# A change to a kernel

A Trainium2 kernel in raw Bass. Each change is traced through the code before it is run; then its result is given, and at the end why.

## The inputs

The reference program's inputs, by name, type and shape:

~~~text
x: float32 [6250, 256]
src: int32 [106250]
dst: int32 [106250]
L0_gnn_W1: float32 [256, 256]
L0_gnn_b1: float32 [256]
L0_gnn_W2: float32 [256, 256]
L0_gnn_b2: float32 [256]
L0_mix_W_qkv: float32 [256, 384]
L0_mix_W_out: float32 [128, 256]
L0_mix_b_out: float32 [256]
L0_ffn_W1: float32 [256, 1024]
L0_ffn_b1: float32 [1024]
L0_ffn_Wg: float32 [1024, 8]
L0_ffn_bg: float32 [8]
L0_ffn_Wd: float32 [8, 1024, 256]
L0_ffn_bd: float32 [8, 256]
L1_gnn_W_self: float32 [256, 256]
L1_gnn_W_neigh: float32 [256, 256]
L1_gnn_b: float32 [256]
L1_mix_w_qkv: float32 [256, 768]
L1_mix_b_qkv: float32 [768]
L1_mix_norm_g: float32 [256]
L1_mix_norm_b: float32 [256]
L1_mix_w_fc1: float32 [256, 768]
L1_mix_b_fc1: float32 [768]
L1_mix_w_fc2: float32 [768, 256]
L1_mix_b_fc2: float32 [256]
L1_ffn_sW1: float32 [256, 256]
L1_ffn_sb1: float32 [256]
L1_ffn_sW2: float32 [256, 128]
L1_ffn_sb2: float32 [128]
L1_ffn_sW3: float32 [128, 256]
L1_ffn_sb3: float32 [256]
L1_ffn_eW1: float32 [4, 256, 128]
L1_ffn_eb1: float32 [4, 128]
L1_ffn_eW2: float32 [4, 128, 64]
L1_ffn_eb2: float32 [4, 64]
L1_ffn_eW3: float32 [4, 64, 256]
L1_ffn_eb3: float32 [4, 256]
L1_ffn_gW: float32 [256, 4]
L1_ffn_gb: float32 [4]
~~~

## The kernel

This version passes the check below. Parts that the changes do not touch are left out, as marked.

~~~python
from contextlib import ExitStack
import concourse.bass as bass
from concourse import mybir
F32 = mybir.dt.float32
BF16 = mybir.dt.bfloat16
I32 = mybir.dt.int32
ALU = mybir.AluOpType
ACT = mybir.ActivationFunctionType
AX = mybir.AxisListType
P = 128
N = 6250
D = 256
E = 106250
T = -(-N // P)
LAST = N - (T - 1) * P
CH = -(-E // P)
CHR = 896
KC = CHR // P
PAD_DST = 8191
RING = 16
VIS = -(-(CH + T - 1) // RING) * RING
VC = CHR // P
HID = 1024
NE = 8
HC = HID // P
REG = (T + 1) * P
JUNK = NE * REG
ZERO = JUNK + P
# ... lines 29 to 32 left out
    def __init__(self, eng, sem, per=0):
        self.eng, self.sem, self.per, self.base, self.k = eng, sem, per, 0, 0
    def tile(self, t):
        assert self.k in (0, self.per)
        self.base, self.k = t * self.per, 0
# ... lines 38 to 42 left out
class Step:
    def __init__(self, sem, depth=2):
        self.sem, self.depth = sem, depth
    def after(self, t):
        return self.sem, t + 1 + self.depth
    def room(self, t):
        return self.sem, t + 1
def tiles(eng, *parts, n=T, unroll=2):
# ... lines 51 to 63 left out
def build(nc, A, out):
    with ExitStack() as ctx:
# ... lines 66 to 68 left out
        def sem(name, keep=False):
            s = nc.alloc_semaphore(name=name)
            if not keep:
                stage_sems.append(s)
            return s
# ... lines 74 to 79 left out
        XN = sb("XN", [P, T * D])
        AR = sb("AR", [P, T * D + T * (D + 1)])
        ACC = AR[:, 0:T * D]
        KV = AR[:, T * D:T * (2 * D + 1)].rearrange("p (t c) -> p t c", c=D + 1)
        KVf = AR[:, T * D:T * (2 * D + 1)]
        R = AR[:, T * D:2 * T * D]
        rows = sb("rows", [P, RING * D])
        wreg = sb("wreg", [P, 3600])
        work = sb("work", [P, 2048])
        mring = sb("mring", [P, 4 * P])
        idx_stage = sb("idx_stage", [P, RING], I32)
        src_idx = sb("src_idx", [P, CHR], I32)
        dst_rel = sb("dst_rel", [P, CHR])
        acc_at = sb("acc_at", [1, CHR], I32)
        slot = sb("slot", [1, T], I32)
        ident = sb("ident", [P, P])
        iota = sb("iota", [P, P])
        one = sb("one", [P, 1])
# ... lines 98 to 102 left out
        dinv = sb("dinv", [P, T])
# ... lines 104 to 106 left out
        gates = sb("gates", [P, 2 * T * NE])
        gate = gates[:, 0:T * NE]
        gtmp = gates[:, T * NE:2 * T * NE]
        gsml = sb("gsml", [P, 2 * T])
        ps = [ctx.enter_context(nc.psum_tensor(f"ps{b}", [P, 512], F32)) for b in range(8)]
        table = [dram(f"table{n}", [T * P, D]) for n in range(3)]
        src_pad, dst_pad = dram("src_pad", [CHR, P], I32), dram("dst_pad", [CHR, P], I32)
        at_dram = dram("at_dram", [CHR], I32)
        h_sorted = dram("h_sorted", [ZERO + P, HID])
        y_sorted = dram("y_sorted", [BLK * P, D])
        pos_f = deg
# ... lines 118 to 129 stand in the diff
            return nc.values_load_multi_w_load_instructions(
                ap, engines=(engine,), min_val=0, max_val=most,
                skip_runtime_bounds_check_because="VectorE clamped these offsets to 0..(T-1)*D before they were stored")[1]
# ... lines 133 to 160 left out
        ones = KVf[:, 7000:7000 + P]
# ... lines 162 to 165 left out
        tot, end, first0, last, cnt0, key, _, _ = (work[:, 1024 + 64 * n:1024 + 64 * n + T] for n in range(8))
# ... lines 167 to 169 left out
        with nc.Block() as block:
            s_x, s_e, s_sp, s_cst, s_iota = (sem(n) for n in ("x_in", "e_in", "e_pad", "consts", "iotas"))
            s_ef, s_et, s_hr, s_lo, s_hd, s_ha, s_hi, s_hm = (sem(n) for n in "ef et high_ready one_lo hi_diff hi_abs one_hi hm".split())
            s_ds, s_tot, s_cv, s_vr, s_vf, s_vt = (sem(n) for n in ("ds", "tot", "cv", "vr", "vf", "vt"))
            s_key, s_srt = sem("sort_key"), sem("sorted")
            s_at, s_ad, s_v0, s_lnf, s_xn, s_ve, s_sl = (sem(n) for n in ("at", "ad", "v0", "lnf", "xn0", "ve", "sl"))
# ... lines 176 to 200 left out
            def _(g):
# ... lines 202 to 224 left out
                for k in range(VC):
                    for a, pad in enumerate((src_pad, dst_pad)):
                        g.indirect_dma_start(out=e_i[:, a, k, :], out_offset=None, in_=pad,
                                             in_offset=bass.IndirectOffsetOnAxis(ap=newton[:, k:k + 1].bitcast(I32), axis=0)
# ... lines 229 to 379 left out
        def col(t):
            return bass.ds(t * D, D)
        xrow = [work[:, b * D:(b + 1) * D] for b in range(2)]
        xT = [work[:, (2 + b) * D:(3 + b) * D] for b in range(2)]
        small = work[:, 1024:2048]
        bias_ps = ps[7]
        def load_bias(sp, dst, src, s):
            sp.dma_start(dst, src.partition_broadcast(P)).then_inc(s, 16)
        def start(eng, *steps):
            for step in steps:
                eng.sem_inc(step.sem, step.depth)
        def steps(prefix, names):
            return [Step(sem(prefix + n)) for n in names.split()]
        def to_table(sp, n, h, s_tab):
            with sp.Fori(0, T) as i:
                sp.wait_ge(*h.after(i))
                sp.dma_start(table[n][bass.ds(i * P, P), :], ACC[:, bass.ds(i * D, D)]).then_inc(s_tab, 16)
            sp.wait_ge(s_tab, T * 16)
        w1kv = wreg[:, 0:1024].rearrange("p (c n) -> p c n", c=2)
        kmax = small[:, 0:P]
        with nc.Block() as block:
# ... lines 401 to 403 left out
            def _(sp):
                sp.dma_start(w1kv[:, :, 0:D], A["L0_gnn_W1"].rearrange("(c p) n -> p c n", p=P)).then_inc(s_w, 16)
                sp.dma_start(w1kv[:, :, D:2 * D], A["L0_mix_W_qkv"][:, P:3 * P].rearrange("(c p) n -> p c n", p=P)).then_inc(s_w, 16)
                to_table(sp, 0, h, s_tab)
            @block.gpsimd
            def _(g):
                g.memset(KV[:, :, D:D + 1], 1.0).then_inc(s_one, 1)
            @block.scalar
            def _(a):
                start(a, row, xt)
                def a_row(t, b):
                    a.wait_ge(*tp.room(t))
                    a.copy(xrow[b], XN[:, col(t)]).then_inc(row.sem, 1)
                def a_xt(t, b):
                    a.wait_ge(*tp.after(t))
                    a.wait_ge(*mm.room(t))
                    a.copy(xT[b], ps[b][:, 0:D]).then_inc(xt.sem, 1)
                tiles(a, (a_row, 0), (a_xt, 0))
            @block.tensor
            def _(pe):
                start(pe, tp, mm)
                pe.wait_ge(s_w, 32)
                def p_tp(t, b):
                    pe.wait_ge(*row.after(t))
                    pe.wait_ge(*xt.room(t))
                    pe.transpose(ps[b][:, 0:P], xrow[b][:, 0:P], ident[:, :])
                    pe.transpose(ps[b][:, P:D], xrow[b][:, P:D], ident[:, :]).then_inc(tp.sem, 1)
                def p_mm(t, b):
                    pe.wait_ge(*xt.after(t))
                    for s in (kv, h, mx):
                        pe.wait_ge(*s.room(t))
                    pe.matmul(ps[2 + b][:, :], xT[b][:, 0:P], w1kv[:, 0, :], start=True, stop=False)
                    pe.matmul(ps[2 + b][:, :], xT[b][:, P:D], w1kv[:, 1, :], start=False, stop=True).then_inc(mm.sem, 1)
                tiles(pe, (p_tp, 0), (p_mm, 1))
            @block.vector
            def _(v):
# ... lines 440 to 442 left out
                def v_h(t, b):
                    v.wait_ge(*mm.after(t))
                    v.tensor_scalar(ACC[:, col(t)], ps[2 + b][:, 0:D], dinv[:, bass.ds(t, 1)], None, ALU.mult).then_inc(h.sem, 1)
# ... lines 446 to 456 left out
        g0 = wreg[:, 1024:1536].rearrange("p (c n) -> p c n", c=2)
        w2 = wreg[:, 1536:2048].rearrange("p (c n) -> p c n", c=2)
        wqT, m1 = wreg[:, 2048:2304], wreg[:, 2304:2560]
        cbd, cT = small[:, 4 * P:5 * P], small[:, 5 * P:6 * P]
        with nc.Block() as block:
            sub, ex, cx = steps("c_", "sub ex cx")
            s_w, s_v, s_p, s_a = sem("c_w"), sem("c_v"), sem("c_p"), sem("c_a")
            @block.sync
            def _(sp):
                sp.dma_start(wq, A["L0_mix_W_qkv"][:, 0:P].rearrange("(c p) n -> p c n", p=P)).then_inc(s_w, 16)
                sp.dma_start(wout, A["L0_mix_W_out"]).then_inc(s_w, 16)
                sp.dma_start(w2, A["L0_gnn_W2"].rearrange("(c p) n -> p c n", p=P)).then_inc(s_w, 16)
                sp.wait_ge(s_w, 48)
            @block.scalar
            def _(a):
                start(a, ex)
                def a_ex(t, b):
                    a.wait_ge(*sub.after(t))
                    a.wait_ge(*cx.room(t))
                    a.activation(erow[b], KV[:, bass.ds(t, 1), 0:P].rearrange("p t c -> p (t c)"), ACT.Exp).then_inc(ex.sem, 1)
                tiles(a, (a_ex, 0))
# ... lines 478 to 501 left out
            def _(v):
# ... lines 503 to 511 left out
                tiles(v, (v_sub, 0))
# ... lines 513 to 520 left out
                v.wait_ge(s_p, 5)
                link(v.tensor_copy(cT, ps[4][:, 0:P]))
                v.wait_ge(s_p, 6)
# ... lines 524 to 704 stand in the diff
        bgr, i8 = wreg[:, 3136:3144], wreg[:, 3144:3152]
        ltri = wreg[:, 3152:3152 + P]
        ones = wreg[:, 3280:3280 + P]
# ... lines 708 to 711 left out
        WD = AR[:, WD0:WD0 + NE * HC * D]
        bdtab = AR[:, WD0 + NE * HC * D:WD0 + NE * HC * D + NE * D]
        hr = [AR[:, WD0 + NE * HC * D + b * HID:WD0 + NE * HC * D + (b + 1) * HID] for b in range(3)]
# ... lines 715 to 720 stand in the diff
        s_wd = sem("s_wd")
        gate3 = gate.rearrange("p (t e) -> p t e", e=NE)
# ... lines 723 to 743 stand in the diff
            if k == 0:
                return v.bn_stats(st, x)
            if k == 1:
# ... lines 747 to 763 left out
        s_gr = [sem(f"f_g{u}") for u in range(RING // 2)]
        s_mv, s_av, s_abs, s_hot = (sem("f_" + n) for n in "visit added abs hot".split())
        srow, ftp, fxt, ffm, fhb, fgl, ft8, fht, flg, fsl, fpf, fps = (
            Step(sem("f_" + n), 1) for n in "srow tp xt mm hb gl t8 ht lg sl pf pos".split())
        s_w, s_k, s_kc, s_ns, s_sl, s_ps = (sem("f_" + n) for n in "w k kc norm route place".split())
        s_sc = [sem(f"f_sc{b}") for b in range(3)]
        NS = NORM + 3
        with nc.Block() as block:
            @block.sync
            def _(sp):
                load_bias(sp, b_row, A["L0_gnn_b2"], s_w)
                sp.dma_start(ff1, A["L0_ffn_W1"].rearrange("(c p) n -> p c n", p=P)).then_inc(s_w, 16)
                sp.dma_start(wg, A["L0_ffn_Wg"].rearrange("(k p) n -> p k n", p=P)).then_inc(s_w, 16)
                load_bias(sp, b1row, A["L0_ffn_b1"], s_w)
                load_bias(sp, bgr, A["L0_ffn_bg"], s_w)
                sp.wait_ge(s_w, 5 * 16)
# ... lines 780 to 783 left out
            def _(g):
                g.memset(ltri, 1.0).then_inc(s_k, 1)
                g.memset(ones, 1.0).then_inc(s_k, 1)
                g.memset(valid, 1.0).then_inc(s_k, 1)
                g.memset(junk_row, 0.0).then_inc(s_k, 1)
                g.iota(idx_stage[:, 4:5], pattern=[[0, 1]], base=0, channel_multiplier=1).then_inc(s_k, 1)
                g.iota(idx_stage[:, 8:16], pattern=[[REG, NE]], base=0, channel_multiplier=0).then_inc(s_k, 1)
                g.wait_ge(s_k, 6)
                g.affine_select(out=ltri, in_=ltri, compare_op=ALU.is_gt, fill=0.0, base=0, pattern=[[1, P]],
                                channel_multiplier=-1).then_inc(s_k, 1)
                g.affine_select(out=valid[:, T - 1:T], in_=valid[:, T - 1:T], compare_op=ALU.is_gt, fill=0.0, base=LAST,
                                pattern=[[0, 1]], channel_multiplier=-1).then_inc(s_k, 1)
                def visit(x):
                    u = x % RING
                    if x >= RING and x % 2 == 0:
                        g.wait_ge(s_mv, x + 2 - RING)
                    g.indirect_dma_start(out=rows[:, u * D:(u + 1) * D], out_offset=None, in_=table[1],
# ... lines 801 to 807 stand in the diff
                                             in_=hr[f % 3], in_offset=None).then_inc(s_sc[f % 3], 16)
                turns(0, T + 4, side, visit)
                for b in range(3):
                    g.wait_ge(s_sc[b], 16 * ((T - 1 - b) // 3 + 1))
            @block.scalar
            def _(a):
                start(a, fgl, fht)
                def one_hot(Q):
                    if Q >= 3:
                        a.wait_ge(s_mv, 4 * Q - 8)
                    for k in range(4):
                        a.activation(hot[Q % 3][:, k * P:(k + 1) * P], iota[:, :], ACT.Abs, scale=-1.0,
                                     bias=dst_rel[:, 4 * Q + k:4 * Q + k + 1]).then_inc(s_abs, 1)
                    a.wait_ge(s_abs, 4 * Q + 4)
                    a.activation(hot[Q % 3], hot[Q % 3], ACT.Relu, scale=-1.0, bias=one[:, :]).then_inc(s_hot, 1)
                def visit(x):
                    if x % 4 == 3 and x // 4 + 2 < VIS // 4:
# ... lines 825 to 838 stand in the diff
            @block.tensor
            def _(pe):
                start(pe, ftp, ffm, ft8, flg, fpf)
                pe.wait_ge(s_k, 8)
                def visit(x):
                    Q = x // 4
# ... lines 845 to 894 stand in the diff
                start(v, srow, fxt, fhb, fsl, fps)
                link = Chain(v, s_kc)
                held = {}
# ... lines 898 to 900 left out
                link(v.tensor_scalar(i8, iota[:, 0:NE], -1.0, float(NE), ALU.mult, ALU.add))
# ... lines 902 to 904 left out
                def visit(x):
                    if x % RING == 0:
                        held["cols"] = loads(mybir.EngineType.DVE, acc_at[0:1, x:x + RING], (T - 1) * D)
                    if x % 2 == 1:
                        v.wait_ge(s_mv, x + 1)
                        for y in (x - 1, x):
# ... lines 911 to 917 stand in the diff
                    if k > 0 or s > 0:
                        v.wait_ge(s_ns, NS * s + k)
                    if k == 0:
                        t = tile_of(s)
                        held["x"] = XN[:, bass.ds(t * D, D)]
                        v.wait_ge(s_w, 5 * 16)
                        v.wait_ge(s_av, bound(s + 1) if s < T - 1 else VIS)
                        v.scalar_tensor_tensor(zbuf, ACC[:, bass.ds(t * D, D)], dinv[:, bass.ds(t, 1)], b_row, ALU.mult,
                                               ALU.add).then_inc(s_ns, 1)
                    elif k == 1:
                        v.scalar_tensor_tensor(held["x"], zbuf, 0.0, held["x"], ALU.max, ALU.add).then_inc(s_ns, 1)
                    elif k < NORM + 2:
                        norm(v, k - 2, held["x"], n_stats, n_w).then_inc(s_ns, 1)
                    else:
                        v.wait_ge(*ftp.room(s))
                        v.tensor_scalar(f_row, held["x"], n_w[:, 0:1], n_w[:, 3:4], ALU.subtract, ALU.mult).then_inc(s_ns, 1)
                        v.wait_ge(s_ns, NS * s + NS)
                        v.sem_inc(srow.sem, 1)
                def route(f, k):
                    v.wait_ge(s_sl, 6 * f + k)
                    if k == 0:
                        v.wait_ge(*flg.after(f))
                        v.wait_ge(*fpf.room(f))
                        v.tensor_tensor(l8, ps[7][:, 0:NE], bgr, ALU.add).then_inc(s_sl, 1)
                    if k == 1:
                        v.tensor_copy(gate[:, bass.ds(tile_of(f) * NE, NE)], l8)
# ... lines 944 to 948 left out
                    if k == 4:
                        if f < T - 1:
                            v.tensor_scalar(sel8, key8, km, None, ALU.is_equal).then_inc(s_sl, 1)
                        else:
                            v.tensor_scalar(sel8, key8, km, valid[:, T - 1:T], ALU.is_equal, ALU.mult).then_inc(s_sl, 1)
                    if k == 5:
                        v.tensor_copy(gtmp[:, bass.ds(tile_of(f) * NE, NE)], sel8).then_inc(s_sl, 1)
                        v.wait_ge(s_sl, 6 * f + 6)
                        v.sem_inc(fsl.sem, 1)
                def place(f, k):
                    v.wait_ge(s_ps, 5 * f + k)
                    if k == 0:
                        v.wait_ge(*fpf.after(f))
                        v.tensor_tensor(rnk8, ps[7][:, NE:2 * NE], cnt, ALU.add).then_inc(s_ps, 1)
                    if k == 1:
                        v.scalar_tensor_tensor(key8, rnk8, 1.0, sel8, ALU.mult, ALU.mult, accum_out=posv).then_inc(s_ps, 1)
# ... lines 965 to 971 left out
                    if k == 4:
                        v.tensor_copy(pos_f[:, bass.ds(tile_of(f), 1)], idx_stage[:, f % 3:f % 3 + 1]).then_inc(s_ps, 1)
                        v.wait_ge(s_ps, 5 * f + 5)
                        v.sem_inc(fps.sem, 1)
                def side(i, q):
# ... lines 977 to 1001 stand in the diff
        NG = 4
        zrow = rows[:, 0:HID]
        tail_i = idx_stage[:, 0:NE]
        ecol = small[:, 600:664]
        bt = [ecol[:, 8 * q:8 * q + 8] for q in range(4)]
        bcol = [ecol[:, 32 + q:33 + q] for q in range(8)]
        btab = [rows[0:1, 3 * HID + q * P:3 * HID + q * P + P].bitcast(I32) for q in range(3)]
        with nc.Block() as block:
            s_v, s_a, s_ti, s_z, s_zt, s_bt, s_bp = (sem("g_" + n) for n in "v a ti z zt bt bp".split())
            mxg, sm = gsml[:, 0:T], gsml[:, T:2 * T]
            @block.sync
            def _(sp):
# ... lines 1014 to 1016 left out
                load_bias(sp, bdtab, A["L0_ffn_bd"].rearrange("e n -> (e n)"), s_wd)
                sp.wait_ge(s_z, 1)
# ... lines 1019 to 1021 left out
            def _(g):
                g.memset(zrow, 0.0).then_inc(s_z, 1)
                g.wait_ge(s_z, 1)
                g.wait_ge(s_ti, 1)
                for e in range(NE):
                    g.indirect_dma_start(out=h_sorted, out_offset=bass.IndirectOffsetOnAxis(ap=tail_i[:, e:e + 1], axis=0),
# ... lines 1028 to 1030 left out
            def _(a):
                a.wait_ge(s_a, 1)
                a.activation(gate, gate, ACT.Exp).then_inc(s_a, 1)
            @block.tensor
            def _(pe):
                pe.wait_ge(s_bp, 1)
                for q in range(3):
                    pe.transpose(ps[0][0:1, q * P:(q + 1) * P], bcol[4 + q], ident[:, :]).then_inc(s_bp, 1)
# ... lines 1039 to 1088 left out
        with nc.Block() as block:
# ... lines 1090 to 1094 left out
            def _(sp):
                def s_h(t, b):
                    at = sp.value_load(hoff[0:1, bass.ds(t, 1)], min_val=0, max_val=ZERO)
# ... lines 1098 to 1106 left out
            def _(a):
                start(a, c2)
                def a_c(t, b):
                    a.wait_ge(*t8.after(t))
                    a.wait_ge(*ex.room(t))
                    a.copy(bT[b][:, 512:1024], ps[2 * b + 1][:, :]).then_inc(c2.sem, 1)
                tiles(a, (a_c, 0), n=BLK)
# ... lines 1114 to 1149 left out
        U = AR[:, T * D:]
# ... lines 1151 to 1160 left out
        hot = [U[:, 3840 + 512 * q:3840 + 512 * (q + 1)] for q in range(4)]
# ... lines 1162 to 1165 left out
        f_row, f_xT = U[:, 9728:9984], U[:, 9984:10240]
# ... lines 1167 to 1255 left out
                def p_tp(t, b):
                    pe.wait_ge(*row.after(t))
                    pe.wait_ge(*xt.room(t))
                    pe.transpose(ps[b % 2][:, 0:P], x3[b][:, 0:P], ident[:, :])
                    pe.transpose(ps[b % 2][:, P:D], x3[b][:, P:D], ident[:, :]).then_inc(tp.sem, 1)
# ... lines 1261 to 1327 left out
            def _(g):
                g.memset(ACC, 0.0).then_inc(s_z3, 1)
                g.memset(rows[:, 3072:3328], 0.0).then_inc(s_z3, 1)
                g.memset(nval, float(N)).then_inc(s_z3, 1)
            @block.scalar
            def _(a):
                a.wait_ge(s_v, 13)
                for c in range(2):
                    a.activation(att[:, c, :], att[:, c, :], ACT.Exp, bias=nmx[:, c:c + 1], scale=64.0 ** -0.5).then_inc(s_a, 1)
# ... lines 1337 to 1412 left out
        s_gr = [sem(f"j_g{u}") for u in range(RING // 2)]
        s_mv, s_av, s_abs, s_hota, s_hotv = (sem("j_" + n) for n in "visit added abs hot_a hot_v".split())
        row, tp, xt, gm, w2s, mh, tn, hx, f1, f2, o = (Step(sem("j_" + n), 1) for n in "row tp xt gm w2 mh tn hx f1 f2 o".split())
        s_gl = sem("j_gl")
        srow, ftp, fxt, gt, lg, e1, pr, e2, l1a, l1, r1, l2, wg, wt, wtc, bw, mu, r2, l3, ad = (
            Step(sem("n_" + n), 1) for n in "srow ftp fxt gt lg e1 pr e2 l1a l1 r1 l2 wg wt wtc bw mu r2 l3 ad".split())
# ... lines 1419 to 1437 left out
            def _(g):
                for x in range(VIS):
                    u = x % RING
                    if x >= RING and x % 2 == 0:
                        g.wait_ge(s_mv, x + 2 - RING)
                    g.indirect_dma_start(out=rows[:, u * D:(u + 1) * D], out_offset=None, in_=table[2],
                                         in_offset=bass.IndirectOffsetOnAxis(ap=src_idx[:, x:x + 1], axis=0)).then_inc(s_gr[u // 2], 16)
# ... lines 1445 to 1510 left out
                def visit(x):
                    if x % 8 == 0 and x // 4 + 2 < VIS // 4:
                        one_hot(x // 4 + 2)
# ... lines 1514 to 1621 left out
                def one_hot(Q):
                    if Q >= 4:
                        v.wait_ge(s_mv, 4 * Q - 12)
                    v.tensor_tensor(hot[Q % 4].rearrange("p (k n) -> p k n", n=P), iota[:, :].unsqueeze(1).broadcast_to([P, 4, P]),
                                    dst_rel[:, 4 * Q:4 * Q + 4].unsqueeze(2).broadcast_to([P, 4, P]), ALU.is_equal).then_inc(s_hotv, 1)
# ... lines 1627 to 1638 left out
                def tile_of(t):
                    return loads(mybir.EngineType.DVE, slot[0:1, t:t + 1], T - 1)[0]
# ... lines 1641 to 1781 left out
~~~

## The check

Each version is built for the chip and then run in the instruction-level simulator with its race detector on. The run must end, and the outputs must be finite and agree with the reference within bounds. A version can fail by a data race, a semaphore race, a deadlock, NaN or inf, wrong values, a read of memory that it has not written, or a refusal by the build. The simulator fills memory that was never written with NaN and refuses most reads of bytes that still belong to an earlier tile.

## Change 1, to the kernel above

~~~diff
--- before.py
+++ after.py
@@ -118,12 +118,7 @@
         pos_all = sb("pos_all", [P, T], I32)
         prob = sb("prob", [P, T])
         s_pool0 = sem("s_pool0", keep=True)
-        s_mm = sem("s_mm", keep=True)
-        s_ac = sem("s_ac", keep=True)
-        s_ab = sem("s_ab", keep=True)
-        s_m = sem("s_m", keep=True)
         s_go = sem("s_go", keep=True)
-        s_g = [sem(f"s_g{u}", keep=True) for u in range(RING)]
         def bc(ap, parts=P):
             return ap.partition_broadcast(parts)
         def loads(engine, ap, most):
@@ -524,181 +519,172 @@
                 link(v.tensor_copy(m1, ps[5][:, 0:D]))
                 v.wait_ge(s_p, 8)
                 link(v.tensor_copy(wreg[:, 1024:1536], ps[6][:, :]))
-        def aggregate(phase, tab, sync=None, side=None):
-            mats = (mring[:, :], gates[:, 0:4 * P])
-            base = phase * VIS
-            def of(name, eng):
-                return side[name](eng) if side and name in side else lambda u, work: None
-            def work_of(i):
-                return [i - n if 0 <= i - n < T else None for n in range(4)] if side else [None] * 4
-            with nc.Block() as block:
-                if sync:
-                    block.sync(sync)
-                @block.scalar
-                def _(a):
-                    extra = of("scalar", a)
-                    for q in range(VIS // 4):
-                        extra(4 * q % RING, work_of(4 * q // RING))
-                        m = mats[q % 2]
-                        if base + 4 * q > 4:
-                            a.wait_ge(s_mm, base + 4 * q - 4)
-                        for k in range(4):
-                            a.activation(m[:, k * P:(k + 1) * P], iota[:, :], ACT.Abs, scale=-1.0,
-                                         bias=dst_rel[:, 4 * q + k:4 * q + k + 1]).then_inc(s_ab, 1)
-                        a.wait_ge(s_ab, base + 4 * q + 4)
-                        a.activation(m, m, ACT.Relu, scale=-1.0, bias=one[:, :]).then_inc(s_m, 1)
-                @block.gpsimd
-                def _(g):
-                    for x in range(VIS):
-                        if x % 4 == 0 and base + x >= RING:
-                            g.wait_ge(s_mm, base + x + 4 - RING)
-                            g.sem_inc(s_go, 1)
-                        u = x % RING
-                        g.indirect_dma_start(out=rows[:, u * D:(u + 1) * D], out_offset=None, in_=tab,
-                                             in_offset=bass.IndirectOffsetOnAxis(ap=src_idx[:, x:x + 1], axis=0)
-                                             ).then_inc(s_g[u], 16)
-                @block.tensor
-                def _(pe):
-                    extra = of("tensor", pe)
-                    for x in range(VIS):
-                        u, at = x % RING, base + x
-                        extra(u, work_of(x // RING))
-                        pe.wait_ge(s_g[u], at // RING * 16 + 16)
-                        if u % 4 == 0:
-                            pe.wait_ge(s_m, at // 4 + 1)
-                        if at >= 4:
-                            pe.wait_ge(s_ac, at - 3)
-                        pe.matmul(ps[u % 4][:, 0:D], mats[u // 4 % 2][:, u % 4 * P:(u % 4 + 1) * P], rows[:, u * D:(u + 1) * D],
-                                  start=True, stop=True).then_inc(s_mm, 1)
-                @block.vector
-                def _(v):
-                    extra = of("vector", v)
-                    for x in range(VIS):
-                        u, at = x % RING, base + x
-                        extra(u, work_of(x // RING))
-                        if u == 0:
-                            cols = loads(mybir.EngineType.DVE, acc_at[0:1, x:x + RING], (T - 1) * D)
-                        v.wait_ge(s_mm, at + 1)
-                        if at > 0:
-                            v.wait_ge(s_ac, at)
-                        acc = ACC[:, bass.ds(cols[u], D)]
-                        v.tensor_tensor(acc, acc, ps[u % 4][:, 0:D], ALU.add).then_inc(s_ac, 1)
-                        if u == RING - 1:
-                            extra(RING, work_of(x // RING))
+        QN = 18
+        def bound(i):
+            return 0 if i <= 0 else min(VIS, -(-(VIS - 1) * i // (T - 1))) if i < T - 1 else VIS
+        def turns(first, last, side, visit):
+            for i in range(first, last):
+                x0, x1 = bound(i), bound(i + 1)
+                for q in range(max(x1 - x0, QN)):
+                    if q < QN:
+                        side(i, q)
+                    if x0 + q < x1:
+                        visit(x0 + q)
+                side(i, QN)
+        def has(t):
+            return 0 <= t < T
         b_row, b_row2 = bias_rows[:, 0:D], bias_rows[:, D:2 * D]
-        s_r0 = sem("r_in", keep=True)
         Rt = R.rearrange("p (t d) -> p t d", d=D)
-        def fetch_x(sp):
-            sp.wait_ge(s_z, 1)
-            for q in range(4):
-                sp.dma_start(Rt[:, 12 * q:12 * q + 12, :],
-                             A["x"][12 * q * P:12 * (q + 1) * P, :].rearrange("(t p) d -> p t d", p=P)).then_inc(s_r0, 16)
-            sp.dma_start(Rt[0:LAST, T - 1, :], A["x"][(T - 1) * P:N, :]).then_inc(s_r0, 16)
-            load_bias(sp, b_row, A["L0_gnn_b1"], s_r0)
-            load_bias(sp, b_row2, A["L0_mix_b_out"], s_r0)
-            sp.wait_ge(s_r0, 7 * 16)
-        s_z = sem("r_zero")
+        r_row, r_xT = work[:, 0:D], work[:, 2 * D:3 * D]
+        b_z = gates[:, 512:768]
+        b_x1, b_xT = work[:, D:2 * D], work[:, 3 * D:4 * D]
+        hot = [mring[:, :], gates[:, 0:4 * P], work[:, 1024:1536], work[:, 1536:2048]]
+        s_gr = [sem(f"b_g{u}") for u in range(RING // 2)]
+        s_mv, s_av, s_abs, s_hot = (sem("b_" + n) for n in "visit added abs hot".split())
+        row, tp, xt, gm, rb, r, bz, bx1, bw, btp, bxt, bmm, bh = (
+            Step(sem("b_" + n), 1) for n in "row tp xt gm rb r z x1 w btp bxt mm h".split())
+        s_x, s_tab, s_z = sem("b_x"), sem("b_tab"), sem("b_zero")
+        banks = [0, 1, 2, 3, 5, 6]
+        def pair(x):
+            return ps[banks[x // 2 % len(banks)]][:, x % 2 * D:(x % 2 + 1) * D]
         with nc.Block() as block:
+            @block.sync
+            def _(sp):
+                sp.wait_ge(s_z, 1)
+                for q in range(4):
+                    sp.dma_start(Rt[:, 12 * q:12 * q + 12, :],
+                                 A["x"][12 * q * P:12 * (q + 1) * P, :].rearrange("(t p) d -> p t d", p=P)).then_inc(s_x, 16)
+                sp.dma_start(Rt[0:LAST, T - 1, :], A["x"][(T - 1) * P:N, :]).then_inc(s_x, 16)
+                load_bias(sp, b_row, A["L0_gnn_b1"], s_x)
+                load_bias(sp, b_row2, A["L0_mix_b_out"], s_x)
+                for s in range(T):
+                    sp.wait_ge(*bh.after(s))
+                    t = loads(mybir.EngineType.SP, slot[0:1, s:s + 1], T - 1)[0]
+                    sp.dma_start(table[1][bass.ds(t * P, P), :], ACC[:, bass.ds(t * D, D)]).then_inc(s_tab, 16)
+                sp.wait_ge(s_tab, T * 16)
             @block.gpsimd
             def _(g):
                 g.memset(R[:, (T - 1) * D:T * D], 0.0).then_inc(s_z, 1)
-        r_row, r_xT = xrow[0], xT[0]
-        row, tp, xt, gm, rb, r = [Step(sem("r_" + n), 1) for n in "row tp xt gm rb r".split()]
-        def mix_scalar(a):
-            start(a, row, xt)
-            def side(u, work):
-                t0 = work[0]
-                if u == 0 and t0 is not None:
-                    a.wait_ge(*tp.room(t0))
-                    a.copy(r_row, XN[:, col(t0)]).then_inc(row.sem, 1)
-                if u == 8 and t0 is not None:
-                    a.wait_ge(*tp.after(t0))
-                    a.wait_ge(*gm.room(t0))
-                    a.copy(r_xT, ps[4][:, 0:D]).then_inc(xt.sem, 1)
-            return side
-        def mix_tensor(pe):
-            start(pe, tp, gm)
-            def side(u, work):
-                t0 = work[0]
-                if u == 5 and t0 is not None:
-                    pe.wait_ge(*row.after(t0))
-                    pe.wait_ge(*r.room(t0))
-                    pe.transpose(ps[4][:, 0:P], r_row[:, 0:P], ident[:, :])
-                    pe.transpose(ps[4][:, P:D], r_row[:, P:D], ident[:, :]).then_inc(tp.sem, 1)
-                if u == 13 and t0 is not None:
-                    pe.wait_ge(*xt.after(t0))
-                    for c in range(2):
-                        ins = pe.matmul(ps[4][:, 0:D], r_xT[:, c * P:(c + 1) * P], g0[:, c, :], start=c == 0, stop=c == 1)
-                    ins.then_inc(gm.sem, 1)
-            return side
-        def mix_vector(v):
-            start(v, rb, r)
-            def side(u, work):
-                t0 = work[0]
-                if u == 9 and t0 is not None:
-                    v.wait_ge(s_r0, 7 * 16)
-                    v.tensor_tensor(R[:, col(t0)], R[:, col(t0)], b_row2, ALU.add).then_inc(rb.sem, 1)
-                if u == RING and t0 is not None:
-                    v.wait_ge(*gm.after(t0))
-                    v.wait_ge(*rb.after(t0))
-                    v.tensor_tensor(R[:, col(t0)], R[:, col(t0)], ps[4][:, 0:D], ALU.add).then_inc(r.sem, 1)
-            return side
-        aggregate(0, table[0], fetch_x, side=dict(scalar=mix_scalar, tensor=mix_tensor, vector=mix_vector))
-        x1 = [small[:, b * D:(b + 1) * D] for b in range(2)]
-        with nc.Block() as block:
-            tp, xt, mm, z, w1, h, wr = steps("b_", "tp xt mm z x1 h wr")
-            s_tab, s_b = sem("b_tab"), sem("b_bias")
-            @block.sync
-            def _(sp):
-                to_table(sp, 1, h, s_tab)
-            @block.gpsimd
-            def _(g):
-                start(g, wr)
-                def g_wr(t, b):
-                    g.wait_ge(*w1.after(t))
-                    g.tensor_tensor(XN[:, col(t)], x1[b], R[:, col(t)], ALU.add).then_inc(wr.sem, 1)
-                tiles(g, (g_wr, 0))
+                for x in range(VIS):
+                    u = x % RING
+                    if x >= RING and x % 2 == 0:
+                        g.wait_ge(s_mv, x + 2 - RING)
+                    g.indirect_dma_start(out=rows[:, u * D:(u + 1) * D], out_offset=None, in_=table[0],
+                                         in_offset=bass.IndirectOffsetOnAxis(ap=src_idx[:, x:x + 1], axis=0)).then_inc(s_gr[u // 2], 16)
             @block.scalar
             def _(a):
-                start(a, xt)
-                def a_xt(t, b):
-                    a.wait_ge(*tp.after(t))
-                    a.wait_ge(*mm.room(t))
-                    a.copy(xT[b], ps[b][:, 0:D]).then_inc(xt.sem, 1)
-                tiles(a, (a_xt, 0))
+                start(a, row, xt, bxt)
+                def one_hot(Q):
+                    if Q >= 4:
+                        a.wait_ge(s_mv, 4 * Q - 12)
+                    for k in range(4):
+                        a.activation(hot[Q % 4][:, k * P:(k + 1) * P], iota[:, :], ACT.Abs, scale=-1.0,
+                                     bias=dst_rel[:, 4 * Q + k:4 * Q + k + 1]).then_inc(s_abs, 1)
+                    a.wait_ge(s_abs, 4 * Q + 4)
+                    a.activation(hot[Q % 4], hot[Q % 4], ACT.Relu, scale=-1.0, bias=one[:, :]).then_inc(s_hot, 1)
+                def visit(x):
+                    if x % 4 == 3 and x // 4 + 3 < VIS // 4:
+                        one_hot(x // 4 + 3)
+                def side(i, q):
+                    m, s = i, i - 1
+                    if q == 0 and has(m):
+                        t = loads(mybir.EngineType.Activation, slot[0:1, m:m + 1], T - 1)[0]
+                        a.wait_ge(*tp.room(m))
+                        a.copy(r_row, XN[:, bass.ds(t * D, D)]).then_inc(row.sem, 1)
+                    if q == 7 and has(m):
+                        a.wait_ge(*tp.after(m))
+                        a.wait_ge(*gm.room(m))
+                        a.copy(r_xT, ps[4][:, 0:D]).then_inc(xt.sem, 1)
+                    if q == 9 and has(s):
+                        a.wait_ge(*btp.after(s))
+                        a.wait_ge(*bmm.room(s))
+                        a.copy(b_xT, ps[7][:, 0:D]).then_inc(bxt.sem, 1)
+                for Q in range(3):
+                    one_hot(Q)
+                turns(0, T + 1, side, visit)
             @block.tensor
             def _(pe):
-                start(pe, tp, mm)
-                def p_tp(t, b):
-                    pe.wait_ge(*w1.after(t))
-                    pe.wait_ge(*xt.room(t))
-                    pe.transpose(ps[b][:, 0:P], x1[b][:, 0:P], ident[:, :])
-                    pe.transpose(ps[b][:, P:D], x1[b][:, P:D], ident[:, :]).then_inc(tp.sem, 1)
-                def p_mm(t, b):
-                    pe.wait_ge(*xt.after(t))
-                    pe.wait_ge(*h.room(t))
-                    pe.matmul(ps[2 + b][:, 0:D], xT[b][:, 0:P], w2[:, 0, :], start=True, stop=False)
-                    pe.matmul(ps[2 + b][:, 0:D], xT[b][:, P:D], w2[:, 1, :], start=False, stop=True).then_inc(mm.sem, 1)
-                tiles(pe, (p_tp, 0), (p_mm, 1))
+                start(pe, tp, gm, btp, bmm)
+                def visit(x):
+                    Q = x // 4
+                    if x % 4 == 0:
+                        pe.wait_ge(s_hot, Q + 1)
+                    if x % 2 == 0:
+                        if x >= 2 * len(banks):
+                            pe.wait_ge(s_av, x + 2 - 2 * len(banks))
+                        pe.wait_ge(s_gr[x % RING // 2], x // RING * 32 + 32)
+                    pe.matmul(pair(x), hot[Q % 4][:, x % 4 * P:(x % 4 + 1) * P], rows[:, x % RING * D:(x % RING + 1) * D],
+                              start=True, stop=True).then_inc(s_mv, 1)
+                def side(i, q):
+                    m, s = i, i - 1
+                    if q == 3 and has(m):
+                        pe.wait_ge(*row.after(m))
+                        pe.wait_ge(*r.room(m))
+                        pe.transpose(ps[4][:, 0:P], r_row[:, 0:P], ident[:, :])
+                        pe.transpose(ps[4][:, P:D], r_row[:, P:D], ident[:, :]).then_inc(tp.sem, 1)
+                    if q == 5 and has(s):
+                        pe.wait_ge(*bx1.after(s))
+                        pe.wait_ge(*bh.room(s))
+                        pe.transpose(ps[7][:, 0:P], b_x1[:, 0:P], ident[:, :])
+                        pe.transpose(ps[7][:, P:D], b_x1[:, P:D], ident[:, :]).then_inc(btp.sem, 1)
+                    if q == 11 and has(m):
+                        pe.wait_ge(*xt.after(m))
+                        for c in range(2):
+                            ins = pe.matmul(ps[4][:, D:2 * D], r_xT[:, c * P:(c + 1) * P], g0[:, c, :], start=c == 0, stop=c == 1)
+                        ins.then_inc(gm.sem, 1)
+                    if q == 13 and has(s):
+                        pe.wait_ge(*bxt.after(s))
+                        for c in range(2):
+                            ins = pe.matmul(ps[7][:, D:2 * D], b_xT[:, c * P:(c + 1) * P], w2[:, c, :], start=c == 0, stop=c == 1)
+                        ins.then_inc(bmm.sem, 1)
+                turns(0, T + 1, side, visit)
             @block.vector
             def _(v):
-                start(v, z, w1, h)
-                v.tensor_copy(bias_ps[:, 0:D], b_row).then_inc(s_b, 1)
-                v.wait_ge(s_b, 1)
-                def v_z(t, b):
-                    v.wait_ge(*w1.room(t))
-                    v.scalar_tensor_tensor(ps[4 + b][:, 0:D], ACC[:, col(t)], dinv[:, bass.ds(t, 1)], bias_ps[:, 0:D],
-                                           ALU.mult, ALU.add).then_inc(z.sem, 1)
-                def v_x1(t, b):
-                    v.wait_ge(*z.after(t))
-                    v.wait_ge(*tp.room(t))
-                    v.wait_ge(*wr.room(t))
-                    v.scalar_tensor_tensor(x1[b], ps[4 + b][:, 0:D], 0.0, XN[:, col(t)], ALU.max, ALU.add).then_inc(w1.sem, 1)
-                def v_h(t, b):
-                    v.wait_ge(*mm.after(t))
-                    v.wait_ge(*z.after(t))
-                    v.tensor_scalar(ACC[:, col(t)], ps[2 + b][:, 0:D], dinv[:, bass.ds(t, 1)], None, ALU.mult).then_inc(h.sem, 1)
-                tiles(v, (v_z, 0), (v_x1, 1), (v_h, 3))
+                start(v, rb, r, bz, bx1, bw, bh)
+                held = {}
+                def visit(x):
+                    if x % RING == 0:
+                        held["cols"] = loads(mybir.EngineType.DVE, acc_at[0:1, x:x + RING], (T - 1) * D)
+                    if x % 2 == 1:
+                        v.wait_ge(s_mv, x + 1)
+                        for y in (x - 1, x):
+                            acc = ACC[:, bass.ds(held["cols"][y % RING], D)]
+                            if y > 0:
+                                v.wait_ge(s_av, y)
+                            v.tensor_tensor(acc, acc, pair(y), ALU.add).then_inc(s_av, 1)
+                def tile_of(t):
+                    return loads(mybir.EngineType.DVE, slot[0:1, t:t + 1], T - 1)[0]
+                def side(i, q):
+                    m, s = i, i - 1
+                    if q == 1 and has(s):
+                        held["s"] = tile_of(s)
+                        v.wait_ge(s_x, 7 * 16)
+                        v.wait_ge(s_av, bound(s + 1) if s < T - 1 else VIS)
+                        v.wait_ge(*bx1.after(s - 1))
+                        v.scalar_tensor_tensor(b_z, ACC[:, bass.ds(held["s"] * D, D)], dinv[:, bass.ds(held["s"], 1)], b_row, ALU.mult,
+                                               ALU.add).then_inc(bz.sem, 1)
+                    if q == 2 and has(s):
+                        v.wait_ge(*bz.after(s))
+                        v.wait_ge(*btp.room(s))
+                        v.wait_ge(*bw.room(s))
+                        v.scalar_tensor_tensor(b_x1, b_z, 0.0, XN[:, bass.ds(held["s"] * D, D)], ALU.max, ALU.add).then_inc(bx1.sem, 1)
+                    if q == 6 and has(s):
+                        v.wait_ge(*bx1.after(s))
+                        v.wait_ge(*r.after(s))
+                        v.tensor_tensor(XN[:, bass.ds(held["s"] * D, D)], b_x1, R[:, bass.ds(held["s"] * D, D)], ALU.add).then_inc(bw.sem, 1)
+                    if q == 10 and has(m):
+                        held["m"] = tile_of(m)
+                        v.wait_ge(s_x, 7 * 16)
+                        v.tensor_tensor(R[:, bass.ds(held["m"] * D, D)], R[:, bass.ds(held["m"] * D, D)], b_row2, ALU.add).then_inc(rb.sem, 1)
+                    if q == 15 and has(m):
+                        v.wait_ge(*gm.after(m))
+                        v.wait_ge(*rb.after(m))
+                        v.tensor_tensor(R[:, bass.ds(held["m"] * D, D)], R[:, bass.ds(held["m"] * D, D)], ps[4][:, D:2 * D], ALU.add).then_inc(r.sem, 1)
+                    if q == 17 and has(s):
+                        v.wait_ge(*bmm.after(s))
+                        v.tensor_scalar(ACC[:, bass.ds(held["s"] * D, D)], ps[7][:, D:2 * D], dinv[:, bass.ds(held["s"], 1)], None,
+                                        ALU.mult).then_inc(bh.sem, 1)
+                turns(0, T + 1, side, visit)
         ff1 = wreg[:, 0:2048].rearrange("p (c n) -> p c n", c=2)
         b1row = wreg[:, 2048:2048 + HID]
         wg = wreg[:, 3072:3072 + HC * NE].rearrange("p (k n) -> p k n", n=NE)
@@ -715,6 +701,7 @@
         hT = AR[:, WD0 + NE * HC * D + 3 * HID:WD0 + NE * HC * D + 4 * HID]
         f_row, f_xT, zbuf = work[:, 0:D], work[:, D:2 * D], work[:, 1536:1536 + D]
         hot = [mring[:, :], work[:, 512:1024], work[:, 1024:1536]]
+        banks = [0, 1, 2, 5, 6]
         l8, key8, sel8, rnk8 = (work[:, 1792 + 8 * q:1800 + 8 * q] for q in range(4))
         m1x, km, posv = (work[:, 1824 + q:1825 + q] for q in range(3))
         n_stats, n_w = newton[:, 0:6], gsml[:, 8:16]
@@ -723,21 +710,7 @@
         gtmp3 = gtmp.rearrange("p (t e) -> p t e", e=NE)
         def expert(e):
             return (e + NE // 2) % NE
-        QN = 18
         NORM = 14
-        def bound(i):
-            return 0 if i <= 0 else min(VIS, -(-(VIS - 1) * i // (T - 1))) if i < T - 1 else VIS
-        def turns(first, last, side, visit):
-            for i in range(first, last):
-                x0, x1 = bound(i), bound(i + 1)
-                for q in range(max(x1 - x0, QN)):
-                    if q < QN:
-                        side(i, q)
-                    if x0 + q < x1:
-                        visit(x0 + q)
-                side(i, QN)
-        def has(t):
-            return 0 <= t < T
         def norm(v, k, x, st, w):
             mean, dev, var, r, z = (w[:, q:q + 1] for q in range(5))
             ri, vi = r.bitcast(I32), var.bitcast(I32)
@@ -801,7 +774,7 @@
                                          in_offset=bass.IndirectOffsetOnAxis(ap=src_idx[:, x:x + 1], axis=0)).then_inc(s_gr[u // 2], 16)
                 def side(i, q):
                     f = i - 4
-                    if q == 6 and has(f):
+                    if q == 16 and has(f):
                         g.wait_ge(*fps.after(f))
                         g.wait_ge(*fgl.after(f))
                         g.indirect_dma_start(out=h_sorted, out_offset=bass.IndirectOffsetOnAxis(ap=idx_stage[:, f % 3:f % 3 + 1], axis=0),
@@ -825,14 +798,14 @@
                         one_hot(x // 4 + 2)
                 def side(i, q):
                     f = i - 2
-                    if q == 9 and has(f):
+                    if q == 10 and has(f):
                         a.wait_ge(*fhb.after(f))
                         a.activation(hr[f % 3], hr[f % 3], ACT.Gelu).then_inc(fgl.sem, 1)
-                    if q == 12 and has(f):
+                    if q == 15 and has(f):
                         a.wait_ge(*ft8.after(f))
                         a.wait_ge(*flg.room(f))
-                        a.copy(hT[:, 0:512], ps[5][:, :])
-                        a.copy(hT[:, 512:1024], ps[6][:, :]).then_inc(fht.sem, 1)
+                        a.copy(hT[:, 0:512], ps[3][:, :])
+                        a.copy(hT[:, 512:1024], ps[4][:, :]).then_inc(fht.sem, 1)
                 one_hot(0)
                 one_hot(1)
                 turns(0, T + 3, side, visit)
@@ -845,50 +818,48 @@
                     if x % 4 == 0:
                         pe.wait_ge(s_hot, Q + 1)
                     if x % 2 == 0:
-                        if x >= 4:
-                            pe.wait_ge(s_av, x - 2)
+                        if x >= 2 * len(banks):
+                            pe.wait_ge(s_av, x + 2 - 2 * len(banks))
                         pe.wait_ge(s_gr[x % RING // 2], x // RING * 32 + 32)
-                    pe.matmul(ps[x // 2 % 2][:, x % 2 * D:(x % 2 + 1) * D], hot[Q % 3][:, x % 4 * P:(x % 4 + 1) * P],
+                    pe.matmul(pair(x), hot[Q % 3][:, x % 4 * P:(x % 4 + 1) * P],
                               rows[:, x % RING * D:(x % RING + 1) * D], start=True, stop=True).then_inc(s_mv, 1)
                 def side(i, q):
                     f = i - 2
-                    if not has(f):
-                        return
-                    if q == 1:
+                    if q == 0 and has(f):
                         pe.wait_ge(*srow.after(f))
                         pe.wait_ge(*fxt.room(f))
-                        pe.transpose(ps[2][:, 0:P], f_row[:, 0:P], ident[:, :])
-                        pe.transpose(ps[2][:, P:D], f_row[:, P:D], ident[:, :]).then_inc(ftp.sem, 1)
-                    if q == 4:
-                        pe.wait_ge(s_w, 5 * 16)
-                        pe.wait_ge(*fxt.after(f))
-                        pe.wait_ge(*fhb.room(f))
-                    if 4 <= q <= 7:
-                        h, c = (q - 4) // 2, q % 2
-                        ins = pe.matmul(ps[3 + h][:, :], f_xT[:, c * P:(c + 1) * P], ff1[:, c, h * 512:(h + 1) * 512],
-                                        start=c == 0, stop=c == 1)
-                        if q == 7:
+                        pe.transpose(ps[7][:, D:D + P], f_row[:, 0:P], ident[:, :])
+                        pe.transpose(ps[7][:, D + P:2 * D], f_row[:, P:D], ident[:, :]).then_inc(ftp.sem, 1)
+                    if q in (5, 6) and has(f):
+                        h = q - 5
+                        if h == 0:
+                            pe.wait_ge(s_w, 5 * 16)
+                            pe.wait_ge(*fxt.after(f))
+                            pe.wait_ge(*fht.room(f))
+                        for c in range(2):
+                            ins = pe.matmul(ps[3 + h][:, :], f_xT[:, c * P:(c + 1) * P], ff1[:, c, h * 512:(h + 1) * 512],
+                                            start=c == 0, stop=c == 1)
+                        if h == 1:
                             ins.then_inc(ffm.sem, 1)
-                    if q in (10, 11):
-                        if q == 10:
+                    if q == 8 and has(f - 1):
+                        pe.wait_ge(*fsl.after(f - 1))
+                        pe.matmul(ps[7][:, NE:2 * NE], ltri, sel8, start=True, stop=True)
+                        pe.matmul(ps[7][:, 2 * NE:3 * NE], ones, sel8, start=True, stop=True).then_inc(fpf.sem, 1)
+                    if q in (12, 13) and has(f):
+                        if q == 12:
                             pe.wait_ge(*fgl.after(f))
-                            pe.wait_ge(*fht.room(f))
-                        for k in range(4 * (q - 10), 4 * (q - 9)):
-                            ins = pe.transpose(ps[5 + k // 4][:, k % 4 * P:(k % 4 + 1) * P], hr[f % 3][:, k * P:(k + 1) * P], ident[:, :])
-                        if q == 11:
+                        for k in range(4 * (q - 12), 4 * (q - 11)):
+                            ins = pe.transpose(ps[3 + k // 4][:, k % 4 * P:(k % 4 + 1) * P], hr[f % 3][:, k * P:(k + 1) * P], ident[:, :])
+                        if q == 13:
                             ins.then_inc(ft8.sem, 1)
-                    if q in (14, 15):
-                        if q == 14:
+                    if q in (17, QN) and has(f):
+                        if q == 17:
                             pe.wait_ge(*fht.after(f))
                             pe.wait_ge(*fps.room(f))
-                        for k in range(4 * (q - 14), 4 * (q - 13)):
+                        for k in range(4 * (q - 17), 4 * (q - 16)):
                             ins = pe.matmul(ps[7][:, 0:NE], hT[:, k * P:(k + 1) * P], wg[:, k, :], start=k == 0, stop=k == HC - 1)
-                        if q == 15:
+                        if q == QN:
                             ins.then_inc(flg.sem, 1)
-                    if q == QN:
-                        pe.wait_ge(*fsl.after(f))
-                        pe.matmul(ps[7][:, NE:2 * NE], ltri, sel8, start=True, stop=True)
-                        pe.matmul(ps[7][:, 2 * NE:3 * NE], ones, sel8, start=True, stop=True).then_inc(fpf.sem, 1)
                 turns(0, T + 3, side, visit)
             @block.vector
             def _(v):
@@ -911,7 +882,7 @@
                             acc = ACC[:, bass.ds(held["cols"][y % RING], D)]
                             if y > 0:
                                 v.wait_ge(s_av, y)
-                            v.tensor_tensor(acc, acc, ps[x // 2 % 2][:, y % 2 * D:(y % 2 + 1) * D], ALU.add).then_inc(s_av, 1)
+                            v.tensor_tensor(acc, acc, pair(y), ALU.add).then_inc(s_av, 1)
                 def tile_of(t):
                     return loads(mybir.EngineType.DVE, slot[0:1, t:t + 1], T - 1)[0]
                 def residual(s, k):
@@ -977,25 +948,23 @@
                     s, f = i - 1, i - 2
                     if 1 <= q <= NS and has(s):
                         residual(s, q - 1)
-                    if q in (1, 2) and has(f - 1):
-                        for k in range(2 * q - 2, 3 * q - 1):
-                            place(f - 1, k)
-                    if not has(f):
-                        return
-                    if q == 3:
+                    if q == 3 and has(f):
                         v.wait_ge(*ftp.after(f))
                         v.wait_ge(*ffm.room(f))
-                        v.tensor_copy(f_xT, ps[2][:, 0:D]).then_inc(fxt.sem, 1)
-                    if q == 8:
+                        v.tensor_copy(f_xT, ps[7][:, D:2 * D]).then_inc(fxt.sem, 1)
+                    if q in (3, 4) and has(f - 1):
+                        for k in range(3 * (q - 3), 3 * (q - 2)):
+                            route(f - 1, k)
+                    if q in (11, 12) and has(f - 1):
+                        for k in range(2 * q - 22, 3 * q - 31):
+                            place(f - 1, k)
+                    if q == 9 and has(f):
                         v.wait_ge(*ffm.after(f))
                         v.wait_ge(*ft8.room(f))
                         if f >= 3:
                             v.wait_ge(s_sc[f % 3], 16 * (f // 3))
                         v.tensor_tensor(hr[f % 3][:, 0:512], ps[3][:, :], b1row[:, 0:512], ALU.add)
                         v.tensor_tensor(hr[f % 3][:, 512:1024], ps[4][:, :], b1row[:, 512:1024], ALU.add).then_inc(fhb.sem, 1)
-                    if q in (16, 17):
-                        for k in range(3 * (q - 16), 3 * (q - 15)):
-                            route(f, k)
                 turns(0, T + 3, side, visit)
         def wide(x, n):
             return x.unsqueeze(2).broadcast_to([P, T, n])
~~~

### Trace

1. Hunks in order.
- Hunk 1 removes the kept semaphores `s_mm`, `s_ac`, `s_ab`, `s_m`, `s_g`; `s_go` stays, without its incrementer in `aggregate`.
- Hunk 2 replaces `aggregate`, the memset block and the x1 block by one block "b". It has `hot` in four slots, `b_z` in `gates[:, 512:768]`, `banks = [0, 1, 2, 3, 5, 6]`, `pair`, side work in `ps[4]` and `ps[7]`, and depth-1 Steps.
- Hunk 3 adds `banks = [0, 1, 2, 5, 6]` for block "f".
- Hunk 4 removes the later copies of `QN`, `bound`, `turns`, `has`.
- Hunk 5 moves the scatter to q 16.
- Hunk 6 moves Gelu to q 10 and the `hT` copies to q 15, from `ps[3]`, `ps[4]`.
- Hunk 7 reorders TensorE in block f: the row transpose goes to `ps[7][:, D:2 * D]`, the `hr` transposes to `ps[3]`, `ps[4]`.
- Hunks 8 and 9 move the VectorE reads, `route` and `place`.

2. Constants. T = 49, CH = 831, VIS = 880. `bound(i)` = ceil(879·i/48): 19, 37, 55, and 880 from i = 48. A turn holds 18 to 20 visits. After `start`, a depth-1 Step has value 1; `after(t)` needs t+2 and `room(t)` needs t+1.

3. `pair` is defined once but reads the enclosing `banks` when called. Block f is traced after the rebinding, so it cycles through five banks, and `2 * len(banks)` is 10 there and 12 in block b. The printed code uses `s_go` nowhere else; any left-out use is not visible.

4. Block b, visits. At x = 12 TensorE reuses bank 0 and waits `s_av` ≥ 2, the adds of visits 0 and 1. VectorE reads a pair after `s_mv` ≥ x+1, when both halves are written. `one_hot(4)` overwrites `hot[0]` after `s_mv` ≥ 4. The gather at x = 16 waits `s_mv` ≥ 2, and TensorE waits `s_gr[0]` ≥ 64 for both DMAs of the pair. At x = 878 the wait is `s_gr[7]` ≥ 54·32+32 = 1760 = 55·32. The four `hot` slots, `b_z`, `r_row`, `r_xT`, `b_x1`, `b_xT` are disjoint.

5. Block b, `ps[4]`. The chain is transpose, ScalarE copy (`tp.after`), matmul (`xt.after`), VectorE add (`gm.after`), next transpose (`r.room`). No two engines overlap. Is the write `XN ← b_x1 + R` ordered after ScalarE's read of that `XN` tile? It waits `r.after(s)`, which follows gm, xt, tp and row of the same tile; that closes it. `ps[7]` has the same chain through `btp`, `bxt`, `bmm` and `bh.room`.

6. Block b, `b_z`. Its write waits `bx1.after(s - 1)`: value 1 at s = 0, met by `start`, and otherwise the previous reader. `b_x1` waits `btp.room` and `bw.room`. Whether tile `slot[s]` has all its adds after `bound(s + 1)` visits depends on the sort, whose lines are left out. GpSimd gathers from `table[0]` while SP stores into `table[1]`, which are different tensors.

7. Block f, banks 3 and 4. The ffn matmuls of f wait `fht.room(f)`, the ScalarE copies of f−1; those follow ft8, fgl and fhb of f−1. The transposes wait `fgl.after(f)`, which follows VectorE's reads at `fhb`. ScalarE copies after `ft8.after(f)`. Both banks stay serial.

8. Block f, bank 7 now has three uses. TensorE in turn i, with f = i−2: q0 transposes into columns 256..511; q8 writes the prefix of f−1 into columns 8..23; q17 and q18 write the logits of f into columns 0..7. VectorE in turn i: q3 copies columns 256..511, then `route(f - 1, 0)` reads columns 0..7; q11 `place(f - 1, 0)` reads columns 8..15. All use 128 partitions. The Trainium skill, "PSUM — Partial Sum Buffer", states that two engines on one bank and quadrant collide even at disjoint columns, and that guards go by bank, not by address.

9. Does the transpose of f+1 overlap a VectorE read of bank 7? Turn 3, q0, f = 1 waits `srow.after(1)`, which VectorE raises at q17 of turn 2 after waiting `s_ns`. VectorE's bank 7 read of turn 2 is the `f_xT` copy at q3, and `fxt.room(1)` names it. In turn 4 the earlier reads, besides the `f_xT` copy, are `route(0, 0)` and `place(0)` of turn 3. VectorE waits on `s_sl` ≥ 6 and `s_ps` ≥ 5 before the `srow` increment, so they are complete. The read `route(f - 1, 0)` of the same turn comes after `v.wait_ge(*ftp.after(f))` in VectorE's queue, because hunk 9 puts the `f_xT` copy first at q3. The transpose has completed by then.

10. Does the prefix write at q8 overlap a read? It waits `fsl.after(f - 1)`, raised after `route` k = 5. That covers the logits read through `s_sl`. The `f_xT` copy of f is covered by `pe.wait_ge(*fxt.after(f))` at q5, earlier in TensorE's queue. For f−1 = 48 no transpose exists. The reads by `place(f - 2)` were covered by `fps.room(f - 1)` at q17 of the previous turn.

11. Do the logits at q17 overlap `place(f - 1)`? They wait `fps.room(f)`: fps ≥ f+1, that is f placements done, including `place(f - 1, 4)` at q12 of this turn. Ranges: q11 gives k 0..1, q12 gives k 2..4. `route` gives k 0..2 and 3..5. The accumulation group over q17 and q18 has only visit matmuls in other banks between its halves, so no `start=True` clears bank 7 mid-group; the later transposes leave columns 0..7 untouched.

12. Shared small buffers. `route(f)` and `place(f)` both use `key8`, now in the order route, place, next route, each ending in a VectorE wait on its own semaphore. `sel8` is rewritten after `fpf.room(f)`. `hr[f % 3]` is rewritten after `s_sc` ≥ 16·(f // 3) and `ft8.room(f)`. The index column `idx_stage[:, f % 3]` is rewritten by `place(f)` at turn f+3; the wait on `s_sc[f % 3]` at q9 of turn f+2 already covers the scatter of f−3.

13. Deadlock in block f. The scatter of f sits at GpSimd turn f+4, q16, and VectorE needs it at turn f+5, q9; it needs `place(f)` from turn f+3. Gathers of later visits queue behind it and need nothing later. TensorE q0 needs VectorE's previous turn, whose visit waits need only TensorE's previous turn. `residual` at q1 needs `bound(s + 1)` = `bound(i)` adds, all issued in earlier turns. ScalarE q10 and q15 sit between `one_hot` calls that wait `s_mv` ≥ 4Q−8, about the current visit; TensorE q12 needs ScalarE q10, which needs TensorE visits up to about q9. Every wait points backwards. The last route and place (48) fall in turn 51, inside `turns(0, T + 3)`.

14. Deadlock in block b. TensorE q3 needs `r` of the previous turn, q5 needs VectorE q2, q11 ScalarE q7, q13 ScalarE q9; VectorE q15 and q17 need TensorE q11 and q13. All point to a lower q or to the previous turn. Turn 49 finishes s = 48 with `s_av` = 880.

15. Weighing. No fault follows from the printed lines. The riskiest new access is the transpose into bank 7 beside the logits read, closed by `v.wait_ge(*ftp.after(f))` ahead of `route` and by `srow.after(f)`. Residual risk lies in left-out lines: the sort bound for block b, other uses of removed semaphores, and the semaphore count. The version is expected to pass.

Verdict before the run: it passes the check (chance of passing: 70 in 100).

### Result

The version passed the check. It also gave the right result on a Trainium2 chip.

## Why change 1 passed

A near version failed with a data race:

~~~text
PsumBankConflict: PSUM bank conflict (core 0): DVE READ(ps4) and the earlier PE WRITE(ps4) both use PSUM bank 4, partitions 0-31, and nothing orders them: the earlier instruction is PE instruction #1142 and engine DVE is only synchronized with PE instructions through #1132.
Prior Instruction I-7626 :  PE Matmult out=[dt.float32@ps4_set+128:[[512, 128], [1, 128]]] in=[dt.float32@ident_set:[[128, 128], [1, 128]], dt.float32@work_set+128:[[2048, 128], [1, 128]]] start_tensor_calc=True stop_tensor_calc=True is_transpose=True tile_size=(128, 128) tile_position=(0, 0)  update:S[b_tp]++1
[cut]
~~~

From that version to this one (the hunks that bear on the fault; 3 others are left out):

~~~diff
--- before.py
+++ after.py
@@ -620,15 +620,14 @@
                     if q == 3 and has(m):
                         pe.wait_ge(*row.after(m))
-                        pe.wait_ge(*xt.room(m))
+                        pe.wait_ge(*r.room(m))
                         pe.transpose(ps[4][:, 0:P], r_row[:, 0:P], ident[:, :])
                         pe.transpose(ps[4][:, P:D], r_row[:, P:D], ident[:, :]).then_inc(tp.sem, 1)
                     if q == 5 and has(s):
                         pe.wait_ge(*bx1.after(s))
-                        pe.wait_ge(*bxt.room(s))
+                        pe.wait_ge(*bh.room(s))
                         pe.transpose(ps[7][:, 0:P], b_x1[:, 0:P], ident[:, :])
                         pe.transpose(ps[7][:, P:D], b_x1[:, P:D], ident[:, :]).then_inc(btp.sem, 1)
                     if q == 11 and has(m):
                         pe.wait_ge(*xt.after(m))
-                        pe.wait_ge(*r.room(m))
                         for c in range(2):
                             ins = pe.matmul(ps[4][:, D:2 * D], r_xT[:, c * P:(c + 1) * P], g0[:, c, :], start=c == 0, stop=c == 1)
~~~

The deciding rule is in the Trainium skill, "PSUM — Partial Sum Buffer": two engines on one bank and quadrant collide even at disjoint columns. The message applies the same rule.

In the new block, `ps[4]` holds two results: the row transposes write `ps[4][:, 0:D]`, which ScalarE copies out, and the matmul at `q == 11` writes `ps[4][:, D:2 * D]`, which VectorE reads at `q == 15`.

The near version guarded by address. Its transposes at `q == 3` waited `xt.room(m)`, which covers only ScalarE's copy of tile m−1, and `r.room(m)` stood at `q == 11`. Nothing ordered the transposes of tile m against VectorE's add for tile m−1.

The message fits. I-7626 is a transpose into `ps4_set+128` that increments `b_tp`, the second transpose at `q == 3`. The VectorE instruction is cut off; it is likely the `q == 15` add, the only VectorE read of `ps[4]` in that block.

This version puts `pe.wait_ge(*r.room(m))` before the transposes. It needs `r` ≥ m+1: the start value 1 plus m finished adds. The add for m−1 follows `gm.after`, and that matmul follows `xt.after`, so the dropped `xt.room(m)` is implied. `bh.room(s)` at `q == 5` is the matching wait for `ps[7]`; there `bx1.after(s)` already follows VectorE's read for tile s−1.

This version was also right on a chip. The near version on a chip is not run.

The trace in hindsight. Step 5 decided it: its chain ends at `r.room`, the wait the near version lacked before the transposes. Step 15 named bank 7 of the later block as riskiest; the near failure was in bank 4.

Step 2 is false in "18 to 20 visits": a turn holds 18 or 19 (`bound(47)` = 861, `bound(48)` = 880), and turns from 48 on hold none. Step 13 is false in "all issued in earlier turns": VectorE adds visits in pairs at odd x, so when `bound(i)` is odd the last needed add is issued at q0 of the same turn (with `bound(1)` = 19, the add of visit 18 comes at x = 19). That is still ahead of the wait at q1, so no deadlock follows.

Steps 1 and 3 (`s_go`) and step 6 (the sort) rested on left-out lines. Steps 8 to 12 did not see the left-out middle parts of `route` and `place`. The pass settles the removed semaphores and the semaphore count, and the sort bound for these inputs.

To carry over. When a change packs two results into different columns of one PSUM bank, check that every TensorE write into that bank is ordered, one way or the other, against every other engine's reads of the same bank and quadrant, not only against the reader of the same columns.
